# A change to a kernel

A Trainium2 kernel in raw Bass. Each change is traced through the code before it is run; then its result is given, and at the end why.

## The inputs

From the reference program:

~~~python
kernel_name = 'mk_decoder_preln_d4_seqx_r4_38baa7'
~~~

The reference program's inputs, by name, type and shape:

~~~text
x: float32 [16, 128, 256]
ctx_768: float32 [16, 128, 192]
L0_attn_Wq: float32 [256, 256]
L0_attn_bq: float32 [256]
L0_attn_Wk: float32 [256, 256]
L0_attn_bk: float32 [256]
L0_attn_Wv: float32 [256, 256]
L0_attn_bv: float32 [256]
L0_attn_Wo: float32 [256, 256]
L0_attn_bo: float32 [256]
L0_xattn_Wq: float32 [256, 256]
L0_xattn_bq: float32 [256]
L0_xattn_Wk: float32 [192, 256]
L0_xattn_bk: float32 [256]
L0_xattn_Wv: float32 [192, 256]
L0_xattn_bv: float32 [256]
L0_xattn_Wo: float32 [256, 256]
L0_xattn_bo: float32 [256]
L0_xattn_ln_gamma: float32 [256]
L0_xattn_ln_beta: float32 [256]
L0_ffn_Wr: float32 [256, 32]
L0_ffn_br: float32 [32]
L0_ffn_Wg_s: float32 [256, 128]
L0_ffn_bg_s: float32 [128]
L0_ffn_Wu_s: float32 [256, 128]
L0_ffn_bu_s: float32 [128]
L0_ffn_Wd_s: float32 [128, 256]
L0_ffn_bd_s: float32 [256]
L0_ffn_Wg: float32 [32, 256, 128]
L0_ffn_bg: float32 [32, 128]
L0_ffn_Wu: float32 [32, 256, 128]
L0_ffn_bu: float32 [32, 128]
L0_ffn_Wd: float32 [32, 128, 256]
L0_ffn_bd: float32 [32, 256]
L1_attn_W_q: float32 [256, 256]
L1_attn_W_k: float32 [256, 256]
L1_attn_W_v: float32 [256, 256]
L1_attn_W_o: float32 [256, 256]
L1_attn_centers: float32 [16, 64, 16]
L1_attn_log_scales: float32 [16, 64]
L1_attn_amplitudes: float32 [16, 64]
L1_xattn_Wq: float32 [256, 1024]
L1_xattn_Wk: float32 [192, 1024]
L1_xattn_Wv: float32 [192, 1024]
L1_xattn_Wo: float32 [1024, 256]
L1_xattn_bo: float32 [256]
L1_ffn_w_gate: float32 [1024, 256]
L1_ffn_w_up: float32 [1024, 256]
L1_ffn_w_down: float32 [256, 1024]
L2_attn_norm_w: float32 [256]
L2_attn_out_w_blk: float32 [256, 512]
L2_attn_out_b_blk: float32 [256]
L2_attn_f_in_w: float32 [1288, 256]
L2_attn_f_conv_w: float32 [768, 4]
L2_attn_f_conv_b: float32 [768]
L2_attn_f_dt_bias: float32 [8]
L2_attn_f_A_log: float32 [8]
L2_attn_f_D: float32 [8]
L2_attn_f_gnorm_w: float32 [512]
L2_attn_f_out_w: float32 [256, 512]
L2_attn_b_in_w: float32 [1288, 256]
L2_attn_b_conv_w: float32 [768, 4]
L2_attn_b_conv_b: float32 [768]
L2_attn_b_dt_bias: float32 [8]
L2_attn_b_A_log: float32 [8]
L2_attn_b_D: float32 [8]
L2_attn_b_gnorm_w: float32 [512]
L2_attn_b_out_w: float32 [256, 512]
L2_xattn_Wq: float32 [256, 512]
L2_xattn_Wk: float32 [192, 512]
L2_xattn_Wv: float32 [192, 512]
L2_xattn_Wout: float32 [512, 256]
L2_xattn_bout: float32 [256]
L2_ffn_Wg: float32 [256, 8]
L2_ffn_W1: float32 [8, 256, 512]
L2_ffn_W2: float32 [8, 512, 256]
L3_attn_proj_w: float32 [256, 256]
L3_attn_proj_b: float32 [256]
L3_attn_wq: float32 [16, 16, 16]
L3_attn_wk: float32 [16, 16, 16]
L3_xattn_Wq: float32 [256, 512]
L3_xattn_Wk: float32 [192, 512]
L3_xattn_Wv: float32 [192, 512]
L3_xattn_Wo: float32 [512, 256]
L3_xattn_bo: float32 [256]
L3_ffn_W_fc: float32 [1024, 256]
L3_ffn_b_fc: float32 [1024]
L3_ffn_A_fc: float32 [16, 256]
L3_ffn_B_fc: float32 [1024, 16]
L3_ffn_W_proj: float32 [256, 1024]
L3_ffn_b_proj: float32 [256]
L3_ffn_A_proj: float32 [16, 1024]
L3_ffn_B_proj: float32 [256, 16]
~~~

## The kernel

This version passes the check below. Parts that the changes do not touch are left out, as marked.

~~~python
from contextlib import ExitStack, contextmanager
import itertools
from itertools import count
import numpy as np
import concourse.bass as bass
from concourse import mybir
F32 = mybir.dt.float32
BF16 = mybir.dt.bfloat16
F32R = mybir.dt.float32r
I32 = mybir.dt.int32
ALU = mybir.AluOpType
ACT = mybir.ActivationFunctionType
AX = mybir.AxisListType
P = 128
BATCH, SEQ, DIM = 16, 128, 256
KD = DIM // P
# ... lines 17 to 19 left out
GT = GROUP * SEQ
# ... lines 21 to 26 left out
def sl(i, n=P):
    return slice(i * n, (i + 1) * n)
# ... lines 29 to 32 left out
        self.side, self.coming, self.issued, self.mine = "left", [], [0, 0], 1
# ... lines 34 to 112 left out
def landed(k, engine):
    if k.due:
        engine.wait_ge(k.loaded[k.mine], 16 * k.due)
# ... lines 116 to 177 left out
def turned(blocks, ident):
# ... lines 179 to 203 left out
def feature_jobs(dst, weights, source, rows, width, bias=None, n0=0):
# ... lines 205 to 210 left out
def token_pairs(k, source, rows, j, weights, columns, bias=None):
# ... lines 212 to 215 left out
def residual_jobs(k, g, source, tiles, weights, bias=None):
    jobs = []
    for j in range(GROUP):
        x = k.x[:, bass.ds(g * GROUP + j, 1), :]
        jobs.append((P, DIM, token_pairs(k, source, [P] * tiles, j, weights, slice(0, DIM), bias), "dve",
                     lambda nc, engine, bank, x=x: nc.vector.tensor_tensor(x, bank.rearrange("p (o d) -> p o d", o=1), x, ALU.add)))
    return jobs
def row_stats(k, dve, link, source, measured):
    nc = k.nc
    for j in range(GROUP):
        last = nc.vector.bn_stats(k.stats[:, j, :], source(j))
    link(last)
    for j in range(GROUP):
        last = nc.vector.bn_aggr(k.moments[:, j, :], k.stats[:, j, :])
    link(last)
    link(nc.vector.tensor_scalar(k.rstd[:, :], k.moments[:, :, 1], LN_EPS, None, ALU.add))
    nc.vector.reciprocal(k.rstd[:, :], k.rstd[:, :]).then_inc(measured, 1)
def row_rstd(k, act, measured, rooted):
    act.wait_ge(measured, 1)
    k.nc.scalar.activation(k.rstd[:, :], k.rstd[:, :], ACT.Sqrt).then_inc(rooted, 1)
def norm_part(k, g, dst, banks=(0, 1), all_tokens=None):
# ... lines 237 to 241 left out
    def _(dve, s):
        row_stats(k, dve, Link(dve, s["step"]), source, s["measured"])
        yield
        dve.wait_ge(s["rooted"], 1)
# ... lines 246 to 249 left out
        dve.wait_ge(s["turned"], GROUP)
# ... lines 251 to 255 left out
    def _(pe, s):
        for j in range(GROUP):
# ... lines 258 to 260 left out
            last.then_inc(s["turned"], 1)
            yield
    @part.scalar
    def _(act, s):
        row_rstd(k, act, s["measured"], s["rooted"])
        yield
        act.wait_ge(s["turned"], GROUP)
# ... lines 268 to 278 left out
def sb(k, stack, name, shape, dtype=F32):
    k.names += 1
    return stack.enter_context(k.nc.sbuf_tensor(f"{name}_{k.names}", shape, dtype, side=k.side))
# ... lines 282 to 284 left out
    k.side = {"left": "right", "right": "left"}[mine]
    yield
    k.side = mine
# ... lines 288 to 297 left out
def weights(k, stack, name, tiles, width):
    w = sb(k, stack, name, [P, tiles, width])
    return w, [(w[:, :, :], rows_of(k.w[name], tiles))]
# ... lines 301 to 306 left out
def l0_attn(k):
    nc = k.nc
    n = "L0_attn_"
    HEADS = 4
    with ExitStack() as stack:
        wq, a = weights(k, stack, n + "Wq", KD, DIM)
# ... lines 313 to 317 left out
        bv, bo = (sb(k, stack, m, [P, DIM]) for m in ("bv", "bo"))
        side = sb(k, stack, "side", [P, 2])
# ... lines 320 to 322 left out
        xT = [k.xT, sb(k, stack, "xT", [P, KD, GT])]
# ... lines 324 to 326 left out
        oT = sb(k, stack, "oT", [P, 2, KD, P])
        attn_w = sb(k, stack, "attn_w", [P, 2, 4, HEADS, P])
# ... lines 329 to 356 left out
        def turned_bank(r):
            return k.ps[:, 4 + r % 2, :]
        mixed_bank, project_bank = k.ps[:, 7, 0:DIM], k.ps[:, 7, DIM:2 * DIM]
        def jobs_of(s):
            g, jj = (s + 1) // GROUP + 1, (s + 1) % GROUP
# ... lines 362 to 372 left out
        for s_ in slots:
# ... lines 374 to 388 left out
        with phase(k, "attention", names) as (block, s_):
# ... lines 390 to 399 left out
            def _(pe):
                def score(b, half):
                    g, j = b // GROUP, b % GROUP
                    if b >= 1:
                        pe.wait_ge(s_["exped"], 4 * (b - 1) + 2 * half + 2)
# ... lines 405 to 414 left out
                    last.then_inc(s_["scored"], 1)
                def make(job):
# ... lines 417 to 425 left out
                    else:
                        if kind == "q" and i == 0 and g >= 1:
                            job_took(pe, ("x", g, 1))
                        for kt in range(KD):
                            if kind == "v":
                                last = nc.tensor.matmul(bank[:, 0:DIM], xT[g % 2][:, kt, sl(i)], wv[:, kt, :], start=kt == 0, stop=kt == KD - 1)
                            else:
                                w = wq if kind == "q" else wk
                                last = nc.tensor.matmul(bank, w[:, kt, sl(i)], xT[g % 2][:, kt, :], start=kt == 0, stop=kt == KD - 1)
                    last.then_inc(s_["made"], 1)
                def turn(b, r):
                    pe.wait_ge(s_["scaled"], 4 * b + r + 1)
                    if 4 * b + r >= 2:
                        pe.wait_ge(s_["copied"], 4 * b + r - 1)
                    else:
                        job_took(pe, jobs_in(4 + r, len(order))[-1])
                    for i in range(HEADS):
                        last = nc.tensor.transpose(turned_bank(r)[:, sl(i)], attn_w[:, b % 2, r, i, :], k.ident[:, :])
                    last.then_inc(s_["turned"], 1)
                def mix(b):
                    g, j = b // GROUP, b % GROUP
                    pe.wait_ge(s_["copied"], 4 * b + 4)
                    if b >= 1:
                        pe.wait_ge(s_["added"], b)
# ... lines 450 to 456 left out
                    last.then_inc(s_["mixed"], 1)
                def project(b):
                    pe.wait_ge(s_["taken"], b + 1)
                    for t in range(KD):
                        last = nc.tensor.matmul(project_bank, oT[:, b % 2, t, :], wo[:, t, :], start=t == 0, stop=t == KD - 1)
                    last.then_inc(s_["projected"], 1)
# ... lines 463 to 487 left out
            def _(dve):
                link = Link(dve, s_["step"])
                v_ = nc.vector
                def peak(b, r):
                    if r % 2 == 0:
                        dve.wait_ge(s_["scored"], 2 * b + r // 2 + 1)
                    link(v_.copy_predicated(scores(r), future[:, :, :], minus[:, :, :]))
                    if b >= 2:
                        dve.wait_ge(s_["exped"], 4 * (b - 2) + r + 1)
                    v_.tensor_reduce(minus_peak[:, b % 2, r, :], scores(r), AX.X, ALU.max, negate=True).then_inc(s_["peaked"], 1)
                def divide(b, half):
                    dve.wait_ge(s_["exped"], 4 * b + 2 * half + 2)
                    if b >= 2:
                        dve.wait_ge(s_["scaled"], 4 * (b - 2) + 2 * half + 2)
                    v_.reciprocal(share[:, b % 2, 2 * half:2 * half + 2, :], total[:, b % 2, 2 * half:2 * half + 2, :]).then_inc(s_["summed"], 1)
                def take_value(job):
                    _, g, j = job
                    dve.wait_ge(s_["made"], order[job] + 1)
                    if g >= 2:
                        dve.wait_ge(s_["mixed"], GROUP * (g - 2) + j + 1)
# ... lines 508 to 513 left out
                def take(b):
                    dve.wait_ge(s_["mixed"], b + 1)
                    if b >= 2:
                        dve.wait_ge(s_["projected"], b - 1)
                    v_.tensor_copy(oT[:, b % 2, :, :].rearrange("p a t -> p (a t)"), mixed_bank).then_inc(s_["taken"], 1)
                def add(b):
                    dve.wait_ge(s_["projected"], b + 1)
                    dve.wait_ge(s_["biased"], b // GROUP + 1)
                    v_.tensor_tensor(k.x[:, b, :], project_bank, k.x[:, b, :], ALU.add).then_inc(s_["added"], 1)
                def normalise(g):
                    dve.wait_ge(s_["rooted"], g)
# ... lines 525 to 533 left out
                for s in slots:
# ... lines 535 to 553 left out
                    if step == 0:
                        row_stats(k, dve, link, lambda j: rows_of_x(g, j), s_["measured"])
# ... lines 556 to 560 left out
            def _(act):
                def exp(b, r):
                    act.wait_ge(s_["peaked"], 4 * b + r + 1)
                    if b >= 2:
                        act.wait_ge(s_["turned"], 4 * (b - 2) + r + 1)
                        act.wait_ge(s_["summed"], 2 * (b - 2) + r // 2 + 1)
                    for i in range(HEADS):
                        last = nc.scalar.activation(attn_w[:, b % 2, r, i, :], scores(r)[:, i, :], ACT.Exp,
                                                    bias=minus_peak[:, b % 2, r, i:i + 1], accum_out=total[:, b % 2, r, i:i + 1])
                    last.then_inc(s_["exped"], 1)
                def copy(b, r):
                    act.wait_ge(s_["turned"], 4 * b + r + 1)
                    if b >= 2:
                        act.wait_ge(s_["mixed"], b - 1)
                    nc.scalar.activation(attn_wT[:, b % 2, r, :], turned_bank(r), ACT.Copy).then_inc(s_["copied"], 1)
                def take_job(job):
                    kind, g, i = job
                    act.wait_ge(s_["made"], order[job] + 1)
                    if kind == "q":
                        if g >= 2:
                            act.wait_ge(s_["scored"], 2 * GROUP * (g - 1))
                        last = nc.scalar.activation(qT[g % 2][:, i, :], job_bank(job), ACT.Identity, scale=0.25, bias=bq[:, i:i + 1])
                    elif kind == "k":
                        if g >= 2:
                            act.wait_ge(s_["scored"], 2 * GROUP * (g - 1))
# ... lines 586 to 588 left out
                    else:
                        if g >= 2:
                            act.wait_ge(s_["made"], order["v", g - 2, GROUP - 1] + 1)
                        last = nc.scalar.activation(xT[g % 2][:, i, :], job_bank(job), ACT.Copy)
                    last.then_inc(s_["act_took"], 1)
                act.wait_ge(s_["sided"], 1)
                for s in slots:
# ... lines 596 to 607 left out
                    if step == 0:
                        act.wait_ge(s_["measured"], g)
                        nc.scalar.activation(k.rstd[:, :], k.rstd[:, :], ACT.Sqrt).then_inc(s_["rooted"], 1)
# ... lines 611 to 613 left out
            def _(pool):
                def bias(g):
                    x = k.x[:, sl(g, GROUP), :]
                    nc.gpsimd.tensor_tensor(x, x, bo[:, :].unsqueeze(1).broadcast_to([P, GROUP, DIM]), ALU.add).then_inc(s_["biased"], 1)
                for s in slots:
                    if s == -2:
                        bias(0)
                    for b, half in ((s, 1), (s + 1, 0)):
                        if 0 <= b < BATCH:
                            pool.wait_ge(s_["summed"], 2 * b + half + 1)
                            for r in (2 * half, 2 * half + 1):
                                w = attn_w[:, b % 2, r, :, :]
                                nc.gpsimd.tensor_tensor(w, w, share[:, b % 2, r, :].unsqueeze(2).broadcast_to([P, HEADS, P]),
                                                        ALU.mult).then_inc(s_["scaled"], 1)
                    g, step = norm_of(s)
                    if step == 1:
                        pool.wait_ge(s_["normed"], GROUP * g)
                        bias(g)
def cross_attention(k, layer, heads, wo_name, bo_name, kept=None, ternary_ahead=False):
    nc = k.nc
    W = heads * 64
    T = W // P
    PB = heads // 8
# ... lines 637 to 643 stand in the diff
            wo, b = weights(k, stack, wo_name, T, DIM)
            wk, c = ctx_weights_twice(k, stack, f"{layer}_Wk", W)
# ... lines 646 to 661 stand in the diff
            return k.ps[:, side, :].rearrange("p (h t) -> p h t", h=4)
        def turned_bank(side):
            return k.ps[:, 2 + side, :]
        mixed_bank, query_bank, first_bank, second_bank = (k.ps[:, n, :] for n in (4, 5, 6, 7))
        def is_unit(n):
            return 0 <= n < UNITS
        def place(n):
            half, j = n // GROUP, n % GROUP
            return half, half // PB, half % PB, j
        def rows_of_x(g, j):
# ... lines 672 to 677 left out
            return (kind, of, i) if 0 <= of < HALVES and (kind, of) != ("keys", 0) else None
        def query_in(s):
            half, jj = (s + 1) // GROUP + 1, (s + 1) % GROUP
            return (half, jj) if half < HALVES else None
        def norm_in(s):
            half, step = (s + 9) // GROUP, (s + 9) % GROUP
            return (half // PB, step) if half % PB == 0 and half // PB < GROUPS and half // PB > 2 // (PB + 1) else (None, None)
        early = [g for g in range(GROUPS) if g <= 2 // (PB + 1)]
        slots = range(-1, UNITS + 1)
        order = {("keys", 0, 0): 0, ("keys", 0, 1): 1} if kept is None else {}
# ... lines 688 to 696 stand in the diff
            def _(sp):
                if kept is not None:
                    sp.dma_start(kT[0][:, :, :], kept.keys[0]).then_inc(s_["keys_in0"], 16)
                    sp.dma_start(v[0][:, :, :], kept.values[0]).then_inc(s_["values_in0"], 16)
                    sp.dma_start(*wo_load[0]).then_inc(s_["wo_in"], 16)
                fetch_next(k, sp)
                if kept is not None:
                    for half in range(1, HALVES):
                        if half >= 2:
                            sp.wait_ge(s_["scored"], GROUP * (half - 1))
                        sp.dma_start(kT[half % 2][:, :, :], kept.keys[half]).then_inc(s_[f"keys_in{half % 2}"], 16)
                        if half >= 2:
                            sp.wait_ge(s_["mixed"], GROUP * (half - 1))
                        sp.dma_start(v[half % 2][:, :, :], kept.values[half]).then_inc(s_[f"values_in{half % 2}"], 16)
            @block.tensor
            def _(pe):
                done = {"double": 0, "project": 0, "xturn": 0}
                def double_took(job):
                    kind, half, _ = job
                    if kept is None:
                        pe.wait_ge(s_["first_took"], order[job] + 1)
                        pe.wait_ge(s_["second_took"], order[job] + 1)
                    else:
                        pe.wait_ge(s_[f"{kind}_in{half % 2}"], 16 * (half // 2 + 1))
                def double(kind, half, i):
                    g, p = half // PB, half % PB
                    if done["double"]:
                        pe.wait_ge(s_["first_took"], done["double"])
                        pe.wait_ge(s_["second_took"], done["double"])
                    if done["project"]:
                        pe.wait_ge(s_["added"], done["project"])
                    if done["xturn"]:
                        pe.wait_ge(s_["x_took"], done["xturn"])
# ... lines 730 to 733 left out
                    for bank, (stationary, moving) in zip((first_bank, second_bank), sides):
                        nc.tensor.matmul(bank, stationary[:, 0, :], moving[:, 0, :], start=True, stop=False)
                    for n, (bank, (stationary, moving)) in enumerate(zip((first_bank, second_bank), sides)):
                        rows = sl(n, 64)
                        last = nc.tensor.matmul(bank, stationary[rows, 1, :], moving[rows, 1, :], start=False, stop=True)
                    last.then_inc(s_["double_made"], 1)
                    done["double"] += 1
                def score(n):
                    half, g, p, j = place(n)
                    if n >= 1:
                        pe.wait_ge(s_["read"], 2 * n)
                    if j == 0:
                        pe.wait_ge(s_["query_took"], GROUP * (half + 1))
# ... lines 747 to 749 left out
                            rows = sl(side, 64)
                            last = nc.tensor.matmul(scores(side)[:, i, :], qT[half % 2][rows, i, sl(j)],
                                                    kT[half % 2][rows, i, sl(j)], start=True, stop=True)
                    last.then_inc(s_["scored"], 1)
                def query(half, jj):
                    g, p = half // PB, half % PB
                    i = GROUP * half + jj
                    if i >= 1:
                        pe.wait_ge(s_["query_took"], i)
# ... lines 759 to 767 stand in the diff
                    pe.wait_ge(s_["query_took"], GROUP * half + jj + 1)
                    pe.wait_ge(s_["sized"], 2)
                    for i in range(2):
                        last = nc.tensor.matmul(query_bank[:, i:i + 1], k.ones[:, :], k.ahead.size[:, i, 0:1], start=True, stop=True)
                    last.then_inc(s_["spread"], 1)
                def turn(n):
                    for side in range(2):
                        pe.wait_ge(s_["scaled"], 2 * n + side + 1)
                        if n >= 1:
                            pe.wait_ge(s_["copied"], 2 * n - 1 + side)
                        for i in range(4):
                            last = nc.tensor.transpose(turned_bank(side)[:, sl(i)], attn_w[:, n % 2, side, i, :], k.ident[:, :])
                        last.then_inc(s_["turned"], 1)
                def turn_x(g, kt):
                    if kept is not None and g == 0 and kt == 0:
                        keep_warm(k, turned_bank(0), 18)
                    pe.wait_ge(s_["normed"], GROUP * (g + 1))
                    if g in early:
                        bank = turned_bank(kt)
                        if g:
                            pe.wait_ge(s_["x_took"], KD * (g - 1) + kt + 1)
                    else:
                        bank = second_bank
                        if done["double"]:
                            pe.wait_ge(s_["second_took"], done["double"])
                        pe.wait_ge(s_["x_took"], KD * g + kt)
                    for j in range(GROUP):
                        last = nc.tensor.transpose(bank[:, sl(j)], k.normed[:, j, sl(kt)], k.ident[:, :])
                    last.then_inc(s_["xturned"], 1)
                    done["xturn"] += 1
                def project(n):
                    half, g, p, j = place(n)
                    pe.wait_ge(s_["taken"], n + 1)
                    if n == 0 and kept is not None:
                        pe.wait_ge(s_["wo_in"], 16)
                    if done["double"]:
                        pe.wait_ge(s_["first_took"], done["double"])
                    if n >= 1:
                        pe.wait_ge(s_["added"], n)
                    for t in range(4):
                        last = nc.tensor.matmul(first_bank[:, 0:DIM], oT[:, n % 2, t, :], wo[:, 4 * p + t, :], start=t == 0, stop=t == 3)
                    last.then_inc(s_["projected"], 1)
                    done["project"] += 1
                def mix(n):
                    half, g, p, j = place(n)
                    pe.wait_ge(s_["copied"], 2 * n + 2)
                    if n >= 1:
                        pe.wait_ge(s_["taken"], n)
# ... lines 816 to 821 left out
                    last.then_inc(s_["mixed"], 1)
                landed(k, pe)
# ... lines 824 to 829 left out
                for jj in range(GROUP):
                    query(0, jj)
                for g in early[1:]:
# ... lines 833 to 843 left out
                    if ternary_ahead and s == SPREAD:
                        spread_sizes()
                    g, step = norm_in(s)
                    if g is not None and step >= 2:
                        turn_x(g, step - 2)
                    if is_unit(s - 1):
                        project(s - 1)
                    if is_unit(s):
                        mix(s)
            @block.vector
# ... lines 854 to 860 stand in the diff
                    if n >= 2:
                        dve.wait_ge(s_["turned"], 2 * (n - 2) + side + 1)
                    v_.tensor_tensor(attn_w[:, n % 2, side, :, :], scores(side),
                                     peak[:, n % 2, side, :].unsqueeze(2).broadcast_to([P, 4, P]), ALU.subtract).then_inc(s_["read"], 1)
                def sum_up(n, side):
                    dve.wait_ge(s_["exped"], 2 * n + side + 1)
                    link(v_.tensor_reduce(total[:, n % 2, side, :], attn_w[:, n % 2, side, :, :], AX.X, ALU.add))
                    v_.reciprocal(share[:, n % 2, side, :], total[:, n % 2, side, :]).then_inc(s_["summed"], 1)
                def take_second(kind, half, i):
                    dve.wait_ge(s_["double_made"], order[kind, half, i] + 1)
                    out = kT[half % 2][:, 2 * i + 1, :] if kind == "keys" else v[half % 2][:, 2 * i + 1, :]
                    v_.tensor_copy(out, second_bank).then_inc(s_["second_took"], 1)
                def measure(g):
                    row_stats(k, dve, link, lambda j: rows_of_x(g, j), s_["measured"])
                def normalise(g):
                    dve.wait_ge(s_["rooted"], g + 1)
                    if g >= 1:
                        dve.wait_ge(s_["xturned"], KD * g)
# ... lines 879 to 881 left out
                def ternary_step(s):
                    ahead = k.ahead
                    if s in SIZED:
                        i = SIZED.index(s)
                        landed_next(k, dve)
                        v_.tensor_reduce(ahead.size[:, i, 0:1], ahead.flat[i], AX.X, ALU.add, apply_absolute_value=True).then_inc(s_["sized"], 1)
                    if s == SPREAD:
                        dve.wait_ge(s_["spread"], 1)
                        v_.tensor_scalar(ahead.size[:, 0:2, 1], query_bank[:, 0:2], 1.0 / ahead.COUNT, 1e-5, ALU.mult, ALU.max).then_inc(s_["spread_read"], 1)
                        dve.wait_ge(s_["spread_read"], 1)
# ... lines 892 to 898 left out
                            link(v_.tensor_scalar(w, w, MAGIC, 1.0, ALU.subtract, ALU.min))
                        else:
                            v_.tensor_scalar(ahead.ternary[i][:, :], w, -1.0, None, ALU.max)
                def add(n):
                    half, g, p, j = place(n)
                    dve.wait_ge(s_["projected"], n + 1)
                    dve.wait_ge(s_["biased"], g + 1)
                    x = rows_of_x(g, j)
                    v_.tensor_tensor(x, first_bank[:, 0:DIM], x, ALU.add).then_inc(s_["added"], 1)
                measure(0)
# ... lines 909 to 918 stand in the diff
                            subtract_max(s + 1, side)
                    if double_in(s):
                        take_second(*double_in(s))
                    if is_unit(s + 1):
                        for side in range(2):
                            sum_up(s + 1, side)
                    g, step = norm_in(s)
                    if step == 0:
# ... lines 927 to 932 stand in the diff
                        ternary_step(s)
            @block.scalar
            def _(act):
                def root(g):
                    act.wait_ge(s_["measured"], g + 1)
                    nc.scalar.activation(k.rstd[:, :], k.rstd[:, :], ACT.Sqrt).then_inc(s_["rooted"], 1)
# ... lines 939 to 945 stand in the diff
                    nc.scalar.activation(out, first_bank, ACT.Copy).then_inc(s_["first_took"], 1)
                def take_query(half, jj):
                    act.wait_ge(s_["query_made"], GROUP * half + jj + 1)
                    nc.scalar.activation(qT[half % 2][:, jj, :], query_bank, ACT.Copy).then_inc(s_["query_took"], 1)
                def exp(n, side):
                    act.wait_ge(s_["read"], 2 * n + side + 1)
                    w = attn_w[:, n % 2, side, :, :]
                    nc.scalar.activation(w, w, ACT.Exp, scale=0.125).then_inc(s_["exped"], 1)
                def copy(n, side):
                    act.wait_ge(s_["turned"], 2 * n + side + 1)
                    if n >= 1:
                        act.wait_ge(s_["mixed"], n)
                    nc.scalar.activation(attn_wT[:, side, :], turned_bank(side), ACT.Copy).then_inc(s_["copied"], 1)
                def take(n):
                    act.wait_ge(s_["mixed"], n + 1)
# ... lines 961 to 966 stand in the diff
                for kt in range(KD):
                    take_x(0, kt)
                if kept is None:
                    take_first("keys", 0, 1)
                for g in early[1:]:
                    root(g)
                for jj in range(GROUP):
                    take_query(0, jj)
                for g in early[1:]:
                    for kt in range(KD):
                        take_x(g, kt)
                for s in slots:
# ... lines 979 to 986 left out
                        take_first(*double_in(s))
                    if is_unit(s + 1):
                        exp(s + 1, 1)
                    if query_in(s):
                        take_query(*query_in(s))
                    g, step = norm_in(s)
                    if step == 0:
                        root(g)
                    elif step in (2, 3):
# ... lines 996 to 1001 stand in the diff
                    nc.gpsimd.tensor_tensor(x, x, bo[:, :].unsqueeze(1).broadcast_to([P, GROUP, DIM]), ALU.add).then_inc(s_["biased"], 1)
                def scale(n, side):
                    pool.wait_ge(s_["summed"], 2 * n + side + 1)
                    w = attn_w[:, n % 2, side, :, :]
# ... lines 1006 to 1011 stand in the diff
                    if is_unit(s + 1):
                        for side in range(2):
                            scale(s + 1, side)
                    g, step = norm_in(s)
                    if step == 1:
                        bias(g)
class Kept:
    JOBS = [(kind, g, i) for g in range(GROUPS) for kind in ("keys", "values") for i in range(2)]
    PIECES = 3 * len(JOBS)
    def __init__(self, k, stack, layer, ring):
        nc = k.nc
        self.k, self.layer, self.RING = k, layer, ring
        self.keys, self.values = (nc.dram_tensor(f"{layer}_{m}", (GROUPS, P, 4 * 512), F32, kind="Internal").ap().rearrange(
            "g p (a n) -> g p a n", a=4) for m in ("keys", "values"))
        self.made, self.took = (stack.enter_context(nc.semaphore(f"{layer}_{m}")) for m in ("made", "took"))
        self.stored = [stack.enter_context(nc.semaphore(f"{layer}_stored{r}")) for r in range(ring)]
    def tables(self, stack):
        self.wk, a = ctx_weights_twice(self.k, stack, f"{self.layer}_Wk", 512)
        self.wv, b = ctx_weights_twice(self.k, stack, f"{self.layer}_Wv", 512)
        return a + b
    def tables_in(self, buffer):
        self.wk, self.wv = (buffer[:, n, :].rearrange("p (a n) -> p a n", a=2) for n in range(2))
        pairs = []
        for w, m in ((self.wk, "Wk"), (self.wv, "Wv")):
            dram = self.k.w[f"{self.layer}_{m}"]
# ... lines 1037 to 1080 left out
def l0_xattn(k):
    nc = k.nc
    n = "L0_xattn_"
    HEADS = 4
    LENGTHS, OUTER, INNER = slice(0, 2 * GROUP), slice(2 * GROUP, 3 * GROUP), slice(3 * GROUP, 4 * GROUP)
    with ExitStack() as stack:
        wq, a = weights(k, stack, n + "Wq", KD, DIM)
        wk, b = ctx_weights(k, stack, n + "Wk", DIM)
        wv, c = ctx_weights(k, stack, n + "Wv", DIM)
        wo, d = weights(k, stack, n + "Wo", KD, DIM)
        bqk = sb(k, stack, "bqk", [P, 2 * DIM])
        bv, bo, gamma, beta = (sb(k, stack, m, [P, DIM]) for m in ("bv", "bo", "gamma", "beta"))
        side = sb(k, stack, "side", [P, 2])
        loads = a + b + c + d + [(bqk[:, 0:DIM], k.w[n + "bq"]), (bqk[:, DIM:2 * DIM], k.w[n + "bk"]), (bv[:, :], k.w[n + "bv"]),
                                 (bo[:, :], k.w[n + "bo"]), (gamma[:, :], k.w[n + "ln_gamma"]), (beta[:, :], k.w[n + "ln_beta"]),
                                 (side[:, :], k.w["side"])]
        yield loads
        xT = [k.xT, sb(k, stack, "xT", [P, KD, GT])]
# ... lines 1099 to 1107 left out
        oT = sb(k, stack, "oT", [P, 2, KD, P])
        attn_w = sb(k, stack, "attn_w", [P, 2, 4, HEADS, P])
# ... lines 1110 to 1113 left out
        def turned_bank(r):
            return k.ps[:, 4 + r % 2, :]
# ... lines 1116 to 1123 left out
        def jobs_of(s):
            g, jj = group_of(s), step_of(s)
            first, second, late = (), (), []
            if in_group(g):
                if jj < 2:
                    first, second = ("qk", g, 2 * jj), ("qk", g, 2 * jj + 1)
                elif jj == 2:
# ... lines 1131 to 1134 left out
            if jj < 2 and in_group(g + 1):
                late.append(("x", g + 1, jj))
# ... lines 1137 to 1144 left out
        for s_ in slots:
# ... lines 1146 to 1156 left out
        names = ("loaded step scored peaked exped summed scaled turned copied mixed taken projected yed made act_took dve_took "
                 "squared rooted inverted normed united k_united resided pool_step outer_normed outered cleared expert")
        with phase(k, "attention", names) as (block, s_):
# ... lines 1160 to 1162 left out
            def all_loaded(engine):
                landed(k, engine)
# ... lines 1165 to 1168 left out
            def _(pe):
                def score(b, half):
                    g, j = b // GROUP, b % GROUP
                    if b >= 1:
                        pe.wait_ge(s_["exped"], 4 * (b - 1) + 2 * half + 2)
# ... lines 1174 to 1183 left out
                    last.then_inc(s_["scored"], 1)
# ... lines 1185 to 1187 left out
                def make(job):
# ... lines 1189 to 1198 left out
                    elif kind == "qk":
# ... lines 1200 to 1203 left out
                        for kt in range(KD):
                            nc.tensor.matmul(out[:, 0:DIM], xT[g % 2][:, kt, sl(i)], wq[:, kt, :], start=kt == 0, stop=kt == KD - 1)
# ... lines 1206 to 1217 left out
                def turn(b, r):
                    pe.wait_ge(s_["scaled"], 4 * b + r + 1)
                    if 4 * b + r >= 2:
                        pe.wait_ge(s_["copied"], 4 * b + r - 1)
                    for i in range(HEADS):
                        last = nc.tensor.transpose(turned_bank(r)[:, sl(i)], attn_w[:, b % 2, r, i, :], k.ident[:, :])
                    last.then_inc(s_["turned"], 1)
                def mix(b):
                    g, j = b // GROUP, b % GROUP
                    pe.wait_ge(s_["copied"], 4 * b + 4)
# ... lines 1228 to 1236 left out
                    last.then_inc(s_["mixed"], 1)
                def project(b):
                    pe.wait_ge(s_["taken"], b + 1)
                    for t in range(KD):
                        last = nc.tensor.matmul(project_bank, oT[:, b % 2, t, :], wo[:, t, :], start=t == 0, stop=t == KD - 1)
                    last.then_inc(s_["projected"], 1)
                for s in slots:
# ... lines 1244 to 1266 left out
                    if turning and here:
                        pe.wait_ge(s_["copied"], 4 * s + 3)
# ... lines 1269 to 1274 left out
            def _(dve):
                link = Link(dve, s_["step"])
                v_ = nc.vector
                def peak(b, r):
                    if r % 2 == 0:
                        dve.wait_ge(s_["scored"], 2 * b + r // 2 + 1)
                    if b >= 2:
                        dve.wait_ge(s_["exped"], 4 * (b - 2) + r + 1)
                    v_.tensor_reduce(minus_peak[:, b % 2, r, :], scores(r), AX.X, ALU.max, negate=True).then_inc(s_["peaked"], 1)
                def divide(b, half):
                    dve.wait_ge(s_["exped"], 4 * b + 2 * half + 2)
                    if b >= 2:
                        dve.wait_ge(s_["scaled"], 4 * (b - 2) + 2 * half + 2)
                    v_.reciprocal(share[:, b % 2, 2 * half:2 * half + 2, :], total[:, b % 2, 2 * half:2 * half + 2, :]).then_inc(s_["summed"], 1)
                def take_job(job):
# ... lines 1290 to 1303 left out
                    elif kind == "q":
                        if g >= 2:
                            dve.wait_ge(s_["scored"], 2 * GROUP * (g - 1))
                        v_.tensor_scalar(qT[g % 2][:, i, :], job_bank(job), 0.25, None, ALU.mult).then_inc(s_["dve_took"], 1)
                    else:
                        dve.wait_ge(s_["cleared"], 2)
                        if g >= 2:
                            dve.wait_ge(s_["mixed"], GROUP * (g - 2) + 2 * i + 2)
# ... lines 1312 to 1318 left out
                def take(b):
                    dve.wait_ge(s_["mixed"], b + 1)
                    if b >= 2:
                        dve.wait_ge(s_["projected"], b - 1)
                    v_.tensor_copy(oT[:, b % 2, :, :].rearrange("p a t -> p (a t)"), mixed_bank).then_inc(s_["taken"], 1)
                def add_y(b):
                    g, j = b // GROUP, b % GROUP
                    dve.wait_ge(s_["projected"], b + 1)
# ... lines 1327 to 1344 left out
                def invert(s):
                    dve.wait_ge(s_["rooted"], round_of(s) + 1)
# ... lines 1347 to 1384 left out
                for s in slots:
                    first, second, late = jobs_of(s)
                    coming, jj = 0 <= s + 1 < BATCH, step_of(s)
# ... lines 1388 to 1539 left out
def l0_ffn(k):
# ... lines 1541 to 1555 left out
    with ExitStack() as stack:
# ... lines 1557 to 1560 left out
        before = sb(k, stack, "before", [P, P])
# ... lines 1562 to 1576 left out
        xT = [k.xT, *(sb(k, stack, "xT", [P, KD, GT]) for _ in range(3))]
# ... lines 1578 to 1581 left out
        which, which_now = sb(k, stack, "which", [P, 8, TOP], mybir.dt.uint32), sb(k, stack, "which_now", [P, 8 * TOP])
# ... lines 1583 to 1608 left out
        def turned_bank(m):
            return k.ps[:, m % 2, 0:DIM]
        JOBS = (("x", 0, 0), ("x", 0, 1), ("route", 0), ("rank", 0), ("shift", 0), ("own", 0), ("choose", 0),
# ... lines 1612 to 1626 left out
        def taken(job):
# ... lines 1628 to 1649 left out
        with phase(k, "experts", names) as (block, s), ExitStack() as more:
# ... lines 1651 to 1820 left out
                    nc.scalar.activation(rstd[:, tiles], rstd[:, tiles], ACT.Sqrt).then_inc(s["rooted"], 1)
# ... lines 1822 to 1862 left out
            def _(dve):
# ... lines 1864 to 1879 left out
                        v.tensor_scalar(rows[:, t, :], k.x[:, t, :], moments[:, t, 0:1], rstd[:, t:t + 1], ALU.subtract, ALU.mult).then_inc(s["normed"], 1)
# ... lines 1881 to 1895 left out
                def mark(g):
                    T = SIZES[g]
# ... lines 1898 to 1923 left out
                def rank(g):
                    T = SIZES[g]
# ... lines 1926 to 2018 left out
def l2_ffn(k):
# ... lines 2020 to 2029 left out
    with ExitStack() as stack:
# ... lines 2031 to 2033 left out
        same, earlier, before, inner, order = (sb(k, stack, m, [P, P]) for m in ("same", "earlier", "before", "inner", "order"))
        starts = sb(k, stack, "starts", [P, TILES, E])
        constants = [(bits, "bits"), (same, "same"), (earlier, "earlier"), (before, "before"), (inner, "inner"), (order, "order")]
        kept = k.kept["L3_xattn"]
# ... lines 2038 to 2042 left out
        xT = sb(k, stack, "xT", [P, 2, 2, KD, P])
# ... lines 2044 to 2078 left out
        def turned_bank(i):
            return k.ps[:, i % 2, 0:DIM]
# ... lines 2081 to 2241 left out
                    v.tensor_scalar(rows[:, t, :], k.x[:, t, :], moments[:, t, 0:1], rstd[:, t:t + 1], ALU.subtract, ALU.mult).then_inc(s["normed"], 1)
# ... lines 2243 to 2306 left out
                    v.tensor_copy(tile_out[:, i % 4, :], down_bank(i)).then_inc(s["taken"], 1)
# ... lines 2308 to 2319 left out
def l3_ffn(k):
# ... lines 2321 to 2329 left out
    with ExitStack() as stack:
# ... lines 2331 to 2342 left out
        x_parts = [[sb(k, stack, f"x_part{g}{i}", [P, KD, GT], F32R) for i in range(2)] for g in range(2)]
# ... lines 2344 to 2346 left out
        oT = sb(k, stack, "oT", [P, KD, GT])
# ... lines 2348 to 2359 left out
        with phase(k, "feed", names) as (block, s):
# ... lines 2361 to 2369 left out
            def _(pe):
                def turn_peaks(which):
                    pe.wait_ge(s["peaked"], which + 1)
                    nc.tensor.transpose(k.ps[0:1, 4, 0:P], size[:, which, 0:1], k.ident[:, :]).then_inc(s["turned"], 1)
                def spread(which):
                    pe.wait_ge(s["maxed"], which + 1)
                    nc.tensor.matmul(k.ps[:, 5, 0:1], k.ones[0:1, 0:P], row_[:, which, 1:2], start=True, stop=True).then_inc(s["spread"], 1)
# ... lines 2377 to 2485 left out
                    v.tensor_copy(size[:, which, 1:2], k.ps[:, 5, 0:1]).then_inc(s["sized"], 1)
# ... lines 2487 to 2489 left out
                        v.tensor_scalar(size[:, which, 3:4], size[:, which, 2:3], 2.0, None, ALU.mult).then_inc(s["sized"], 1)
# ... lines 2491 to 2537 left out
                    v.tensor_tensor(x, k.ps[:, TURN[half], :].rearrange("p (j c) -> p j c", j=GROUP), x, ALU.add).then_inc(s["added"], 1)
# ... lines 2539 to 2573 left out
                    nc.scalar.activation(rstd[:, tiles], rstd[:, tiles], ACT.Sqrt).then_inc(s["rooted"], 1)
# ... lines 2575 to 2634 left out
def l1_attn(k):
    nc = k.nc
    H, D, C = 16, 16, 64
    PAIRS, T, R = H // 2, 2, 4
# ... lines 2639 to 2641 left out
    with ExitStack() as stack:
        wq, a = weights(k, stack, n + "W_q", KD, DIM)
# ... lines 2644 to 2651 left out
        xT = k.xT
# ... lines 2653 to 2657 left out
        share, oT = sb(k, stack, "share", [P, T, GT]), sb(k, stack, "oT", [P, T, GT])
# ... lines 2659 to 2688 left out
        JOBS = [w for g in SLOTS for w in slot_work(g) if w[0] != "round"]
# ... lines 2690 to 2699 left out
        with phase(k, "affinity", names) as (block, s):
# ... lines 2701 to 2865 left out
            def _(dve):
# ... lines 2867 to 2964 left out
                def mix_in_halves():
                    g = GROUPS - 1
                    read = sum("dve" in takers(j) for j in JOBS[:JOBS.index(("sum", g, 0))])
# ... lines 2968 to 3019 left out
def l1_ffn(k):
# ... lines 3021 to 3028 left out
    with ExitStack() as stack:
# ... lines 3030 to 3048 left out
        kept = k.kept["L2_xattn"]
# ... lines 3050 to 3067 left out
        JOBS = [job for slot in range(-1, GROUPS + 1) for job in jobs_of(slot)]
# ... lines 3069 to 3264 left out
                        last = v.tensor_scalar(here[:, j, :], here[:, j, :], inverse[:, j:j + 1], MAGIC, ALU.mult, ALU.add).then_inc(s["scaled"], 1)
# ... lines 3266 to 3309 left out
def l2_attn(k):
    nc = k.nc
    INNER, STATE, HEADS, WIDTH, TAPS = 512, 128, 8, 64, 4
    M, CH = INNER // P, (INNER + 2 * STATE) // P
    COLS = 2 * INNER + 2 * STATE + HEADS
    JOBS = CH + M
# ... lines 3316 to 3321 left out
    with ExitStack() as stack:
# ... lines 3323 to 3410 left out
        x_parts = [sb(k, stack, f"x_part{i}", [P, KD, GT], F32R) for i in range(2)]
        normed = sb(k, stack, "normed", [P, GROUP, DIM])
# ... lines 3413 to 3435 left out
        with phase(k, "scan", names) as (block, s):
# ... lines 3437 to 3441 left out
            def _(pe):
# ... lines 3443 to 3518 left out
                def spread(u, h):
# ... lines 3520 to 3707 left out
            def _(dve):
# ... lines 3709 to 3717 left out
                def tap(u, m):
# ... lines 3719 to 3721 left out
                    for number in range(TAPS - 1):
                        shift = TAPS - 1 - number
                        early, shifted = slice(0, SEQ - shift), slice(shift, SEQ)
# ... lines 3725 to 3811 left out
                    v.scalar_tensor_tensor(x, k.ps[:, j % 2, 0:DIM], scale[u % 2][:, j:j + 1], x, ALU.mult, ALU.add).then_inc(s["added"], 1)
# ... lines 3813 to 3843 left out
def l3_attn(k):
# ... lines 3845 to 3856 left out
    with ExitStack() as stack:
        wp, a = weights(k, stack, n + "proj_w", KD, DIM)
        wq, b = weights(k, stack, n + "wq", KD, P)
# ... lines 3860 to 3867 left out
        xT = [k.xT, *(sb(k, stack, f"xT{i}", [P, KD, GT]) for i in range(1, GROUPS))]
# ... lines 3869 to 4013 left out
        SB, PB = 3, 4
# ... lines 4015 to 4028 left out
        def scored(n):
# ... lines 4030 to 4241 left out
                    g_.tensor_tensor(sums[:, :, :, :], unturned[:, :, 0:2, 0:VW], unturned[:, :, 2:4, 0:VW], ALU.add).then_inc(s["summed"], 1)
# ... lines 4243 to 4250 left out
                    g_.tensor_tensor(x, x, fresh[:, :, :, :], ALU.add).then_inc(s["added"], 1)
# ... lines 4252 to 4365 left out
        k.side = ("left", "right")[i % 2]
# ... lines 4367 to 4394 left out
        k.kept = {layer: Kept(k, stack, layer, ring) for layer, ring in (("L2_xattn", 2), ("L3_xattn", 4))}
        k.gathered = [stack.enter_context(nc.semaphore(f"gathered{r}")) for r in range(6)]
        k.xT = sb(k, stack, "xT", [P, KD, GT])
        k.normed = sb(k, stack, "normed", [P, GROUP, DIM])
# ... lines 4399 to 4438 left out
    w["side"] = np.tile(np.repeat(np.eye(2, dtype=np.float32), 16, axis=0), (4, 1))
# ... lines 4440 to 4456 left out
~~~

## The check

Each version is built for the chip and then run in the instruction-level simulator with its race detector on. The run must end, and the outputs must be finite and agree with the reference within bounds. A version can fail by a data race, a semaphore race, a deadlock, NaN or inf, wrong values, a read of memory that it has not written, or a refusal by the build. The simulator fills memory that was never written with NaN and refuses most reads of bytes that still belong to an earlier tile.

## Change 1, to the kernel above

~~~diff
--- before.py
+++ after.py
@@ -637,7 +637,6 @@
     HALVES = GROUPS * PB
     UNITS = GROUP * HALVES
     with ExitStack() as stack:
-        wq, a = weights(k, stack, f"{layer}_Wq", KD, W)
         bo = sb(k, stack, "bo", [P, DIM])
         kT, v = [], []
         if kept is None:
@@ -646,16 +645,19 @@
             wv, d = ctx_weights_twice(k, stack, f"{layer}_Wv", W)
         else:
             b, c, d = [], [], []
-        yield a + b + c + d + [(bo[:, :], k.w[bo_name])]
+        with ExitStack() as opening:
+            wq, a = weights(k, opening, f"{layer}_Wq", KD, W)
+            yield a + b + c + d + [(bo[:, :], k.w[bo_name])]
+        attn_w = sb(k, stack, "attn_w", [P, 2, 2, 4, P])
+        wq_parts = [sb(k, stack, f"wq_part{i}", [P, KD, W], F32R) for i in range(2)]
         if kept is not None:
             wo, wo_load = weights(k, stack, wo_name, T, DIM)
         while len(kT) < 2:
             kT.append(sb(k, stack, "kT", [P, 4, GT]))
             v.append(sb(k, stack, "v", [P, GROUP, 512]))
-        xT = [k.xT, sb(k, stack, "xT", [P, KD, GT])]
+        x_parts = [[sb(k, stack, f"x_part{g}{i}", [P, KD, GT], F32R) for i in range(2)] for g in range(2)]
         qT = [sb(k, stack, "qT", [P, 4, GT]) for _ in range(2)]
-        oT = sb(k, stack, "oT", [P, 2, 4, P])
-        attn_w = sb(k, stack, "attn_w", [P, 2, 2, 4, P])
+        oT = k.xT[:, :, :].rearrange("p a (t c) -> p a t c", t=4)
         attn_wT = sb(k, stack, "attn_wT", [P, 2, 4 * P])
         peak, total, share = (sb(k, stack, f"attn_{m}", [P, 2, 2, 4]) for m in ("peak", "total", "share"))
         def scores(side):
@@ -688,9 +690,9 @@
         for s_ in slots:
             if double_in(s_):
                 order[double_in(s_)] = len(order)
-        names = ("scored read step exped summed scaled turned copied mixed taken query_made query_took double_made "
-                 "first_took second_took projected added measured rooted normed xturned x_took biased ")
-        names += "keys_in0 keys_in1 values_in0 values_in1 wo_in" if kept is not None else "sized spread spread_read"
+        names = ("scored read step exped summed scaled turned copied mixed taken query_made query_took "
+                 "projected added measured rooted normed xturned x_took biased x_high wq_split ")
+        names += "keys_in0 keys_in1 values_in0 values_in1 wo_in" if kept is not None else "double_made first_took second_took sized spread spread_read"
         SIZED, SPREAD, ROUNDING = (10, 12), 16, range(18, 30, 2)
         with phase(k, "cross", names) as (block, s_):
             @block.sync
@@ -759,9 +761,14 @@
                     if ternary_ahead and (half, jj) == query_in(SPREAD + 1):
                         pe.wait_ge(s_["spread_read"], 1)
                     if jj == 0:
+                        pe.wait_ge(s_["x_high"], KD * (g + 1))
                         pe.wait_ge(s_["x_took"], KD * (g + 1))
+                    if g == 0:
+                        pe.wait_ge(s_["wq_split"], PB + p + 1)
                     for kt in range(KD):
-                        last = nc.tensor.matmul(query_bank, wq[:, kt, sl(4 * p + jj)], xT[g % 2][:, kt, :], start=kt == 0, stop=kt == KD - 1)
+                        for a, b in ((0, 0), (0, 1), (1, 0)):
+                            last = nc.tensor.matmul(query_bank, wq_parts[a][:, kt, sl(4 * p + jj)], x_parts[g % 2][b][:, kt, :],
+                                                    start=(kt, a, b) == (0, 0, 0), stop=(kt, a) == (KD - 1, 1))
                     last.then_inc(s_["query_made"], 1)
                 def spread_sizes():
                     half, jj = query_in(SPREAD)
@@ -854,7 +861,13 @@
             def _(dve):
                 link = Link(dve, s_["step"])
                 v_ = nc.vector
+                def x_low(g, kt):
+                    dve.wait_ge(s_["x_high"], KD * g + kt + 1)
+                    bank = turned_bank(kt) if g in early else second_bank
+                    v_.tensor_tensor(x_parts[g % 2][1][:, kt, :], bank, x_parts[g % 2][0][:, kt, :].bitcast(F32), ALU.subtract).then_inc(s_["x_took"], 1)
                 def subtract_max(n, side):
+                    if (n, side) == (0, 0):
+                        dve.wait_ge(s_["wq_split"], 2 * PB)
                     if side == 0:
                         dve.wait_ge(s_["scored"], n + 1)
                     link(v_.tensor_reduce(peak[:, n % 2, side, :], scores(side), AX.X, ALU.max))
@@ -909,10 +922,16 @@
                 normalise(0)
                 if kept is None:
                     take_second("keys", 0, 0)
+                for kt in range(KD):
+                    x_low(0, kt)
+                if kept is None:
                     take_second("keys", 0, 1)
                 for g in early[1:]:
                     measure(g)
                     normalise(g)
+                for g in early[1:]:
+                    for kt in range(KD):
+                        x_low(g, kt)
                 for s in slots:
                     if is_unit(s + 1):
                         for side in range(2):
@@ -927,6 +946,8 @@
                         measure(g)
                     if step == 1:
                         normalise(g)
+                    if step in (2, 3):
+                        x_low(g, step - 2)
                     if is_unit(s - 1):
                         add(s - 1)
                     if ternary_ahead:
@@ -939,7 +960,9 @@
                 def take_x(g, kt):
                     act.wait_ge(s_["xturned"], KD * g + kt + 1)
                     bank = turned_bank(kt) if g in early else second_bank
-                    nc.scalar.activation(xT[g % 2][:, kt, :], bank, ACT.Copy).then_inc(s_["x_took"], 1)
+                    nc.scalar.activation(x_parts[g % 2][0][:, kt, :], bank, ACT.Copy).then_inc(s_["x_high"], 1)
+                def wq_high(p):
+                    nc.scalar.activation(wq_parts[0][:, :, sl(p, 512)], wq[:, :, sl(p, 512)], ACT.Copy).then_inc(s_["wq_split"], 1)
                 def take_first(kind, half, i):
                     act.wait_ge(s_["double_made"], order[kind, half, i] + 1)
                     out = kT[half % 2][:, 2 * i, :] if kind == "keys" else v[half % 2][:, 2 * i, :]
@@ -961,6 +984,9 @@
                     if n >= 2:
                         act.wait_ge(s_["projected"], n - 1)
                     nc.scalar.activation(oT[:, n % 2, :, :], mixed_bank.rearrange("p (a t) -> p a t", a=4), ACT.Copy).then_inc(s_["taken"], 1)
+                landed(k, act)
+                for p in range(PB):
+                    wq_high(p)
                 root(0)
                 if kept is None:
                     take_first("keys", 0, 0)
@@ -996,6 +1022,10 @@
                         take_x(g, step - 2)
             @block.gpsimd
             def _(pool):
+                def wq_low(p):
+                    pool.wait_ge(s_["wq_split"], PB + p)
+                    nc.gpsimd.tensor_tensor(wq_parts[1][:, :, sl(p, 512)], wq[:, :, sl(p, 512)], wq_parts[0][:, :, sl(p, 512)].bitcast(F32),
+                                     ALU.subtract).then_inc(s_["wq_split"], 1)
                 def bias(g):
                     pool.wait_ge(s_["normed"], GROUP * (g + 1))
                     x = k.x[:, sl(g, GROUP), :]
@@ -1006,6 +1036,8 @@
                     nc.gpsimd.tensor_tensor(w, w, share[:, n % 2, side, :].unsqueeze(2).broadcast_to([P, 4, P]),
                                             ALU.mult).then_inc(s_["scaled"], 1)
                 landed(k, pool)
+                for p in range(PB):
+                    wq_low(p)
                 for g in early:
                     bias(g)
                 for s in slots:
~~~

### Trace

1. The diff, hunk by hunk.
 - `wq` moves from `stack` to an inner `opening` stack, which closes after the yield.
 - `attn_w` is then the first allocation, followed by two F32R `wq_parts`. `x_parts` (2×2, F32R) replaces `xT`, and `oT` becomes a view of `k.xT`.
 - Names: adds `x_high` and `wq_split`; `double_made first_took second_took` exist only when `kept is None`.
 - `query` gains waits on `x_high` and `wq_split`, and runs three products per `kt`.
 - DVE gains `x_low`, and a `wq_split` wait in `subtract_max(0, 0)`.
 - DVE start-up and slots call `x_low`.
 - ACT: `take_x` writes the high part and increments `x_high`; `wq_high` and `landed(k, act)` are new.
 - Pool: `wq_low` runs before `bias`.

2. Does `attn_w` overlay `wq`, and does anything else? `attn_w` is 2·2·4·128·4 = 8192 bytes per partition. `wq` is 2·W·4: 4096 for W = 512 (PB = 1), 8192 for W = 1024 (PB = 2). The first allocation after the release covers all of `wq` in both cases. In the kept case `wo` is allocated after `attn_w`, so its unwaited DMA `sp.dma_start(*wo_load[0])` misses the old `wq` bytes.

3. Can `attn_w` be written while `wq` is still read? Readers are `wq_high` (ACT) and `wq_low` (Pool), PB each, all incrementing `wq_split`. The first `attn_w` writer is the DVE subtract in `subtract_max(0, 0)`, behind `dve.wait_ge(s_["wq_split"], 2 * PB)`. `exp` waits `read`; Pool's `scale` waits `summed`. Later units follow on DVE. Who fills `wq`? The prefetch load list still holds `a`, and ACT waits `landed`; Pool waits it too. Every half of `attn_w` is written by the subtract before it is read, so no stale tile is read under the new name.

4. Can different increments meet a `wq_split` wait? With PB = 2, ACT raises 0→1→2. Pool's p = 0 waits 2; Pool has added nothing, so only both ACT increments satisfy it. It goes to 3, p = 1 waits 3, then 4. PE waits `PB + p + 1`: 3 for p = 0, 4 for p = 1. With PB = 1: ACT 1, Pool 2, PE waits 2. The order is a single chain, and each value has one meaning. Groups g > 0 need no wait, since PE passed the waits in g = 0 for every p.

5. Query arithmetic. `wq_parts[0]` is rounded `wq`, `[1]` the residual; `x_parts` likewise. Products are high·high, high·low, low·high. Start is at (0,0,0) only, stop at kt = 1, (1,0), the sixth matmul. Both operands are F32R, the output is a 512-column bank of fp32. The dropped low·low term is tiny. The loop's `a, b` are locals of `query`, so no closure is disturbed.

6. Are the operands legal? `x_low` takes one PSUM input and one SBUF input on DVE, within the Trainium skill's one-PSUM-input rule for VectorE. `wq_low` has only SBUF operands, as GpSimd requires. ACT's Copy reads PSUM or SBUF. The F32R outputs are bitcast to F32 only for the subtraction.

7. Does splitting the PSUM read between ACT and DVE collide or let PE overwrite? `x_low(g, kt)` waits `x_high ≥ KD*g + kt + 1`, after ACT's read. `x_took` now comes from DVE after both reads. In early groups `turn_x` waits `KD*(g-1)+kt+1`; late ones reuse `second_bank` with `x_took ≥ KD*g+kt`. For late g = 2: kt = 0 waits 4, kt = 1 waits 5, the first `x_low`. `double` waits `done["xturn"]`, covering both. First `turn` in the turned banks: query(1,0) on slot −1 already waits `x_took` 4 for early group 1, and query(0,0) waits 2 for group 0. The skill's rule of separating engines by bank is met.

8. Start-up deadlock? DVE: normalise(0), second(0,0), `x_low(0,0)`, `x_low(0,1)`, second(0,1). ACT: `wq_high`, root(0), first(0,0), take_x twice, first(0,1). PE lines 824 to 829 are left out; the added DVE sequence has the same interleaving as ACT's. For either placement of the second `double`, its waits are on first(0,0), second(0,0) and possibly `x_took` 2, all earlier in those queues. With early [0,1], DVE's `x_low(1,0)` waits `x_high` 3; ACT gets there after four `take_query`, which need `x_took` 2 and `wq_split`, both already available. `measure(1)` precedes this, so root(1) is not blocked.

9. Steady slot, PB = 1, s = 1: `norm_in` gives (2, 2). DVE's `x_low(2, 0)` waits ACT `take_x(2, 0)`, which waits PE `turn_x`. PE's printed waits there need normed (slot 0) and `x_took` 4 from start-up. ACT may stand after `take` or `exp`: `exp(2,1)` needs DVE's subtract, earlier in the slot; `mix` needs copied and taken; `project(0)` needs `taken` and no new DVE work of this slot. `add(0)` comes after `x_low`, but only a later project or double needs it. No cycle. Last group 3 is at s = 5, 6 with the same distances; None steps skip.

10. Reuse of `x_parts[g % 2]`: take_x(2) is at s = 1, 2, while half 0's queries were taken by ACT before the slots. `x_low` follows `x_high`, inheriting that order. For g = 3, half 1's queries are taken at slots −1 to 2, before s = 5. PB = 2 has larger distances still.

11. `oT` in `k.xT`: 512 columns split as t = 4, c = 128, with two slots, matching [P,2,4,P]. The phase no longer uses `k.xT` as input in any printed line. `take(n)` waits `projected` n − 1 for slot reuse; PE waits `taken`. The old contents belong to the prior phase.

12. Missing semaphores in the kept case? `first_took` waits are under `done["double"]`, which stays 0 without doubles, since kept takes its keys by DMA. The definition of `double_in` is partly left out; a kept phase running `take_second` would wait on doubles that PE never makes. Space: PB = 2 grows by 16 + 12 − 4 − 8 = 16 KiB; the total cannot be formed from the printed lines.

13. No fault follows from the traced lines. The riskiest access is DVE's first write of `attn_w` over the released `wq`, closed by `dve.wait_ge(s_["wq_split"], 2 * PB)`. What remains is space on the unseen layers. The forecast is a pass.

Verdict before the run: it passes the check (chance of passing: 79 in 100).

### Result

The version passed the check. It also gave the right result on a Trainium2 chip.

## Why change 1 passed

A near version failed with a data race:

~~~text
RaceCondition: Single-core race (core 0)
WRITE(attn_w_165) without proper synchronization with prior op READ(L1_xattn_Wq_127) which is Pool instruction #443, but this WRITE is only synchronized with Pool instructions through #442.
Prior Instruction I-24677 :  PL TensorTensor wait:S[cross7_wq_split]>=3 out=[dt.float32r@wq_part1_167_set+512:[[2048, 128], [1024, 2], [1, 512]]] in=[dt.float32@L1_xattn_Wq_127_set+512:[[2048, 128], [1024, 2], [1, 512]], dt.float32@wq_part0_166_set+512:[[2048, 128], [1024, 2], [1, 512]]] op=AluOpType.subtract  update:S[cross7_wq_split]++1
[cut]
~~~

From that version to this one:

~~~diff
--- before.py
+++ after.py
@@ -867,4 +867,6 @@
                     v_.tensor_tensor(x_parts[g % 2][1][:, kt, :], bank, x_parts[g % 2][0][:, kt, :].bitcast(F32), ALU.subtract).then_inc(s_["x_took"], 1)
                 def subtract_max(n, side):
+                    if (n, side) == (0, 0):
+                        dve.wait_ge(s_["wq_split"], 2 * PB)
                     if side == 0:
                         dve.wait_ge(s_["scored"], n + 1)
~~~

The riskiest spot is the new tenant of the released `wq`: `opening` closes after the yield, `attn_w` is allocated next, and `wq_high` and `wq_low` still read `wq` inside the phase. The first writer of `attn_w` is the DVE subtract in `subtract_max(0, 0)`.

The near version lacks only `if (n, side) == (0, 0): dve.wait_ge(s_["wq_split"], 2 * PB)`. Its message pairs WRITE(attn_w_165) with the Pool read of L1_xattn_Wq_127, instruction #443, which waits `wq_split>=3`. The width of 1024 gives PB = 2, so this is `wq_low(1)`. DVE was already ordered behind #442, likely through `query`: with p = 0 PE waits for `PB + p + 1` = 3, which is `wq_low(0)`'s increment, and DVE then waits for `scored`. Nothing in that chain required value 4 before unit 0.

Waiting for 2 * PB = 4 covers both ACT and both Pool reads. The increments form one chain, ACT to 2, Pool to 3 and then 4, so 4 means all readers finished. The later `attn_w` writers on ACT and Pool follow this subtract through `read`, `exped` and `summed`; the later DVE subtracts come after the same wait on DVE.

The rule comes from the message: a write into reused bytes must be synchronized with the last read of the old tensor. The version passed the check and, separately, gave the right result on the chip.

The trace in hindsight. Step 3 decided it, with step 4 supplying the counts: the near run names exactly the pair, `attn_w` against a Pool read of `wq`, that step 3 closed with the 2 * PB wait. The recounts hold: 8192 bytes for `attn_w`, 4096 or 8192 for `wq`, waits 2, 3 and 4, and 16 KiB growth for PB = 2.

Step 12 is false in a side remark: "would wait on doubles that PE never makes". With `kept` set, `names` contains no `double_made` at all, so that phase has no such semaphore to wait on. Its statement that the `first_took` waits are under `done["double"]` also misses the one in `double_took`, which stands under `if kept is None` and is skipped in the kept case all the same.

Steps 8, 9 and 12 rested partly on left-out lines: the PE start-up, slot bodies and `double_in`. The result settles these doubts and the open space total: the build accepted the kernel and the run ended.

To carry over. When a tensor is released while engines in the phase still read it, check that the first write to the new tensor in those bytes waits for the last read by every engine, not merely for the part that earlier data dependencies happen to cover.
